# A change to a kernel

A Trainium2 kernel in raw Bass. Each change is traced through the code before it is run; then its result is given, and at the end why.

## The inputs

From the reference program:

~~~python
kernel_name = 'mk_metaformer_d2_conv_nchw96_r2_c54151'
~~~

The reference program's inputs, by name, type and shape:

~~~text
x: float32 [16, 48, 64, 64]
L0_conv_dw_w: float32 [4, 48, 1, 3, 3]
L0_conv_dw_b: float32 [4, 48]
L0_conv_pw_w: float32 [4, 48, 48, 1, 1]
L0_conv_pw_b: float32 [4, 48]
L0_conv_router_w: float32 [4, 48]
L0_conv_router_b: float32 [4]
L0_ffn_W1: float32 [192, 48]
L0_ffn_b1: float32 [192]
L0_ffn_W2: float32 [48, 192]
L0_ffn_b2: float32 [48]
L1_conv_ln_w: float32 [48]
L1_conv_ln_b: float32 [48]
L1_conv_in_w: float32 [4, 192, 48]
L1_conv_conv_w: float32 [4, 96, 4]
L1_conv_conv_b: float32 [4, 96]
L1_conv_xp_w: float32 [4, 38, 96]
L1_conv_dt_w: float32 [4, 96, 6]
L1_conv_dt_b: float32 [4, 96]
L1_conv_A_log: float32 [4, 96, 16]
L1_conv_Dp: float32 [4, 96]
L1_conv_out_w: float32 [4, 48, 96]
L1_ffn_W1: float32 [192, 48]
L1_ffn_b1: float32 [192]
L1_ffn_W2: float32 [48, 192]
L1_ffn_b2: float32 [48]
~~~

## The kernel

This version passes the check below. Parts that the changes do not touch are left out, as marked.

~~~python
from contextlib import ExitStack
import numpy as np
import concourse.bass as bass
from concourse import mybir
F32 = mybir.dt.float32
F16 = mybir.dt.float16
F8 = mybir.dt.float8e5
ALU = mybir.AluOpType
ACT = mybir.ActivationFunctionType
AXX = mybir.AxisListType.X
B, C, H, W = 16, 48, 64, 64
R = 2 * C
PX = H * W
PAIRS = B // 2
CH = 512
NCH = PX // CH
ROWS = CH // W
E = 4
# ... lines 19 to 21 left out
GRP = 32
GB = 4
NG = GRP // GB
ST = GRP * 2
QH = H // 2
L = QH * QH
DI = 2 * C
# ... lines 29 to 33 left out
BLK = 32
# ... lines 35 to 59 left out
def program(nc, a):
# ... lines 61 to 65 left out
    with ctx:
        ident = sb("ident", [128, 128])
        centre = sb("centre", [R, R])
# ... lines 69 to 72 left out
        sel_centre = sb("sel_centre", [128, 128])
# ... lines 74 to 104 left out
        st = sb("st", [128, 8, ST])
        nrm = sb("nrm", [128, 6, ST + 2])
        cb = sb("cb", [128, R])
        cb2 = sb("cb2", [128, R])
        x = sb("x", [R, PX])
        xd = sb("xd", [128, GRP, R])
        col = sb("col", [R, PX])
# ... lines 112 to 114 left out
        def cut(rows, n, dt=F32, at=None):
# ... lines 116 to 121 left out
        pix = cut(128, GRP * R).rearrange("p (g r) -> p g r", g=GRP)
        pix2 = cut(128, GRP * R).rearrange("p (g r) -> p g r", g=GRP)
# ... lines 124 to 128 left out
        xin = cut(R, PX)
# ... lines 130 to 169 left out
        ps = ctx.enter_context(nc.psum_tensor("ps", [128, 8, 512], F32))
        def two(b, rows=128):
            return ps[0:rows, b:b + 2, :].rearrange("p b n -> p (b n)")
# ... lines 173 to 205 left out
        hf_ready = sem("hf_ready")
# ... lines 207 to 209 left out
        yf_ready = sem("yf_ready")
        ffn_done = sem("ffn_done")
        centre_ready = sem("centre_ready")
        half_products = sem("half_products")
        pix_ps = sem("pix_ps")
        pix_act = sem("pix_act")
        pix_dve = sem("pix_dve")
        ln_act = sem("ln_act")
        ln_dve = sem("ln_dve")
        cen_ps = sem("cen_ps")
# ... lines 220 to 245 left out
        loads = [
            (ident[:], "ident"), (centre[:], "centre"), (average[:], "average"),
            (pool_mask[:], "pool_mask"), (dct_t[:], "dct_t"), (dct_i[:], "dct_i"),
            (sel_centre[:], "sel_centre"), (spread[:], "spread"), (gather[:], "gather"),
# ... lines 250 to 256 left out
        LN_FIRST, LN_PAIR = 3 * NCH, 3 * NCH
        T_IN, C_COL, T_ROW, C_ROW, T_NORM, T_OUT, C_INVH, T_BACK, C_INVW = range(9)
        NCR = GRP * R // 512
        SIZE = {s: NG for s in range(9)}
        SIZE[C_ROW] = NCR
        BY_ACT = [T_IN, C_COL, T_ROW, C_ROW, T_NORM, C_INVH, T_BACK]
        PS_PAIR = sum(SIZE.values())
        ACT_PAIR = sum(SIZE[s] for s in BY_ACT)
        def ps_before(s):
            return sum(SIZE[t] for t in range(s))
# ... lines 267 to 279 stand in the diff
        def image(t):
            return t.rearrange("p (h w) -> p h w", w=W)
        def taps_of(window, k):
            dy, dx = divmod(k, 3)
            return window[:, dy:dy + ROWS, dx:dx + W]
        def stream_parts(first, last):
            if first:
                return ("ffn0",) * NCH + ("norm",) * NCH
# ... lines 288 to 293 stand in the diff
            for slot in range(G):
                prep(slot, 0)
            first()
            for v in range(UNITS):
                for m in range(G):
# ... lines 299 to 302 left out
            last()
# ... lines 304 to 306 left out
        def settled(eng):
            eng.nop(nofuse=True)
        block = ctx.enter_context(nc.Block())
        @block.sync
        def _(sync):
            for dst, name in loads:
                sync.dma_start(dst, a[name]).then_inc(const_in, 16)
            sync.dma_start(xin, a["x"][0]).then_inc(x_in, 16)
            sync.wait_ge(xm_ready, NCH)
            sync.dma_start(xin, a["x"][1]).then_inc(x_in, 16)
            def pair(p, last):
                def shifted(v):
# ... lines 319 to 321 left out
                    for h in range(2):
                        sync.dma_start(xs[h * C:(h + 1) * C, i, PADL - h:XSW],
                                       xq[i * C:(i + 1) * C, q * L:q * L + XSW - PADL + h]).then_inc(xs_in[i], 16)
                def spread_delta(v, m):
# ... lines 326 to 328 left out
                    if m == 0:
                        sync.wait_ge(delta_out, (p * UNITS + v + 1) * 16)
                        settled(sync)
                    if v or m >= DBC:
                        sync.wait_ge(da_ready, n - DBC + 1)
                    sync.dma_start(dbc[:, m % DBC, :],
                                   a["dl"][v % 2][g * DG:(g + 1) * DG, :].rearrange("(o d) n -> o d n", o=1)
                                   .broadcast_to([NS, DG, L])).then_inc(dbc_in[m % DBC], 16)
                def load_window(t):
                    i = t % 2
                    if t >= 2:
                        sync.wait_ge(taps_ps, (p + 1) * NCH + t - 1)
                        settled(sync)
# ... lines 342 to 357 left out
                def conv(slot, v):
                    if not last and slot == SP_STORE and v:
                        store_mixed(v - 1)
                    if not last and slot == SP_LOAD and v + 1 < UNITS:
                        load_window(v + 1)
                if not last:
                    sync.wait_ge(ffn_done, p * 2 * NCH + NCH)
                    sync.dma_start(a["xsp"], x[:]).then_inc(x_spilled, 16)
                    sync.wait_ge(normed, p * LN_PAIR + LN_FIRST)
                    sync.dma_start(a["pn"], padded).then_inc(pn_out, 16)
                sync.wait_ge(xs_zero, p + 1)
                settled(sync)
                sync.wait_ge(pix_act, p * ACT_PAIR + act_before(C_INVH))
                if not last:
                    settled(sync)
# ... lines 373 to 375 left out
                if not last:
# ... lines 377 to 379 left out
                if not last:
                    store_mixed(NCH - 1)
                    for i in range(2):
                        sync.wait_ge(xm_out[i], (p + 1) * 16 * (NCH // 2))
                        settled(sync)
                    sync.dma_start(x[:], a["xsp"]).then_inc(x_back, 16)
                    sync.wait_ge(mo_copied, (p + 1) * 2 * QUADS)
                    sync.dma_start(xin, a["x"][p + 2]).then_inc(x_in, 16)
                    sync.wait_ge(pix_ps, p * PS_PAIR + ps_before(C_INVH))
                    sync.dma_start(col[:], a["xm"]).then_inc(xm_in, 16)
                for j in range(NCH):
                    sync.wait_ge(ffn_done, p * 2 * NCH + NCH + j + 1)
# ... lines 392 to 397 left out
                sync.wait_ge(out_stored[j], 16 * PAIRS)
        @block.tensor
        def _(pe):
            pe.wait_ge(const_in, CONST_IN)
            for q in range(QUADS):
# ... lines 403 to 409 stand in the diff
                        pe.wait_ge(squared, n + 1)
                        if not (parts[0] == "norm" and t - 1 < LN_DEPTH):
                            pe.wait_ge(logged, n - LN_DEPTH + 1)
                        pe.matmul(ps[0:R, LN_DEPTH + j % LN_DEPTH, :], average[:], sq[:, j % LN_DEPTH, :],
                                  start=True, stop=True).then_inc(averaged, 1)
                    if t < len(parts):
                        j, n = t % NCH, n0 + t
                        ready(t)
                        if not (parts[0] == "norm" and t < LN_DEPTH):
                            pe.wait_ge(normed, n - LN_DEPTH + 1)
                        pe.matmul(ps[0:R, j % LN_DEPTH, :], centre[:], src[parts[t]][:, j * CH:(j + 1) * CH],
                                  start=True, stop=True).then_inc(centred, 1)
                    if is_ffn(parts, t - 2):
                        j = t - 2
                        layer = int(parts[j] == "ffn1")
                        pe.wait_ge(normed, n0 + j + 1)
                        if j == 0:
                            ready(NCH - 1)
                        if j > 0:
                            pe.wait_ge(hf_ready, f0 + j)
                        settled(pe)
                        for b in range(3):
                            mm = pe.matmul(ps[:, 4 + b, :], w1[:, layer, b, :], xq8[:, j % 2, :],
                                           start=True, stop=True)
                        mm.then_inc(fc1_ready, 1)
                    if is_ffn(parts, t - 3):
                        j = t - 3
                        layer = int(parts[j] == "ffn1")
                        pe.wait_ge(h8_ready, f0 + j + 1)
                        if j > 0:
                            pe.wait_ge(yf_ready, f0 + j)
                        settled(pe)
                        for b in range(3):
                            mm = pe.matmul(ps[0:R, 7, :], w2[:, layer, b, :],
# ... lines 444 to 449 stand in the diff
            def turn(src, rows_in, rows_out, ready):
                for c in range(NG):
                    ready(c)
                    for g in range(GB):
                        mm = pe.transpose(ps[0:rows_out, c, g * rows_in:(g + 1) * rows_in],
                                          src(c * GB + g), ident[0:rows_in, 0:rows_in])
                    mm.then_inc(pix_ps, 1)
            def transform(src, mat, ready):
                for c in range(NG):
                    ready(c)
                    for g in range(GB):
                        mm = pe.matmul(ps[0:R, c, g * 128:(g + 1) * 128], src(c * GB + g), mat[:],
                                       start=True, stop=True)
                    mm.then_inc(pix_ps, 1)
            def first_ready(t):
                if t == 0:
                    pe.wait_ge(xm_ready, NCH)
# ... lines 467 to 473 stand in the diff
                if t < NCH:
                    if t >= 4:
                        pe.wait_ge(gelu_ready, t - 3)
                    for k in range(TAPS):
                        mm = pe.matmul(ps[0:R, t % 4, :], diag[:, k, :],
                                       taps_of(padded[:, t * ROWS:t * ROWS + ROWS + 2, :], k),
                                       start=(k == 0), stop=(k == TAPS - 1))
                    mm.then_inc(taps_ps, 1)
                if t >= 1:
                    j = t - 1
                    pe.wait_ge(gelu_ready, j + 1)
                    if j >= 4:
# ... lines 486 to 508 stand in the diff
                            pe.wait_ge(ln_dve, p * LN_DVE + step + c // (NG // 2))
                    return ready
                def all_by_act(stage):
                    def ready(c):
                        if c == 0:
                            pe.wait_ge(pix_act, p * ACT_PAIR + act_before(stage))
                    return ready
                transform(lambda g: pix[:, g, :], dct_t, by_half(D_MASKED))
                turn(lambda g: col[:, g * 128:(g + 1) * 128], R, 128, all_by_act(T_ROW))
                for c in range(NCR):
                    turned = -(-(c + 1) * 512 // (GB * R))
                    pe.wait_ge(pix_act, p * ACT_PAIR + act_before(T_ROW) + turned)
                    pe.matmul(ps[:, c, :], dct_t[:], flat(pix2)[:, c * 512:(c + 1) * 512], start=True,
                              stop=True).then_inc(pix_ps, 1)
                turn(lambda g: pix[:, g, :], 128, R, by_half(D_NORMED2))
                pe.wait_ge(pix_act, p * ACT_PAIR + act_before(C_INVH))
                settled(pe)
                def prep(slot, v):
# ... lines 527 to 529 left out
                    if slot == PE_XI:
# ... lines 531 to 535 left out
                        for c in range(2):
                            if c and v >= 2 and not last:
                                pe.wait_ge(pwb_ready, (p + 1) * NCH + v - 1)
                            for j in range(2):
                                mm = pe.matmul(ps[0:DI, 6 + c, :], w_in[:, q, j, :],
                                               xs[:, i, c * 512 + 2 * j:c * 512 + 2 * j + 512],
                                               start=(j == 0), stop=(j == 1))
                            mm.then_inc(xi_ps, 1)
# ... lines 544 to 572 left out
                def broadcast_u(v, m):
# ... lines 574 to 581 left out
                    rows = [slice((b + c) * BLK, (b + c + 1) * BLK) for c in range(2)]
                    pe.matmul(ps[:, bank, :], spread[rows[0], r, :], u[rows[0], i, 0:512],
                              start=True, stop=True)
                    pe.matmul(ps[:, bank + 1, :], spread[rows[1], r, :], u_low[rows[1], i, :],
# ... lines 586 to 593 left out
                def states(v, r):
                    pe.wait_ge(pr_ready, (p * UNITS + v) * G + TRIO * (r + 1))
                    for c in range(2):
                        for b in range(TRIO):
                            mm = pe.matmul(ps[b * BLK:(b + 1) * BLK, c, :], gather[:, r, :],
                                           hs[:, (r * TRIO + b) % HSS, c * 512:(c + 1) * 512],
                                           start=False, stop=(r == GPB - 1), skip_group_check=True)
                    mm.then_inc(y_acc, 1)
                def project(q, c, bank):
                    pe.wait_ge(yz_ready, p * UNITS + 2 * q + 2)
                    for i in range(2):
                        mm = pe.matmul(ps[0:R, bank, :], wo[:, q, i, :], yz[:, i, c * 512:(c + 1) * 512],
                                       start=(i == 0), stop=(i == 1))
                    mm.then_inc(mo_ready, 1)
# ... lines 608 to 624 left out
                def conv(slot, v):
                    if last:
                        return
                    if slot in CONV_TAPS:
# ... lines 629 to 636 left out
                        for k in CONV_TAPS[slot]:
                            mm = pe.matmul(ps[0:R, 7, :], diag[:, k, :], taps_of(win[:, v % 2], k),
                                           start=(k == 0), stop=(k == TAPS - 1), skip_group_check=True)
                        if k == TAPS - 1:
                            mm.then_inc(taps_ps, 1)
# ... lines 642 to 644 left out
                def final():
                    states(UNITS - 1, GPB - 1)
                    project(QUADS - 1, 0, 6)
                    if not last:
# ... lines 649 to 652 left out
                turn(lambda g: col[:, g * 128:(g + 1) * 128], R, 128, lambda c: None)
                transform(lambda g: xd[:, g, :], dct_i,
                          lambda c: pe.wait_ge(pix_dve, p * 2 * NG + c + 1))
                turn(lambda g: xq[:, g * 128:(g + 1) * 128], R, 128, all_by_act(T_BACK))
                transform(lambda g: pix[:, g, :], dct_i,
                          lambda c: pe.wait_ge(pix_act, p * ACT_PAIR + act_before(T_BACK) + c + 1))
                def ready(t):
                    if t < NCH:
                        pe.wait_ge(pix_dve, p * 2 * NG + NG + max(t + 1, 4))
                    if t == NCH:
                        pe.wait_ge(xm_in, (p + 1) * 16)
# ... lines 664 to 670 stand in the diff
        @block.scalar
        def _(act):
            act.wait_ge(const_in, CONST_IN)
            exp_table = lambda: act.preload_act_table_set("natural_log_exp_and_others")
# ... lines 675 to 681 stand in the diff
                        e = int(parts[t - 1] != "norm")
                        old = not (parts[0] == "norm" and t - 1 < LN_DEPTH)
                        act.wait_ge(averaged, n + 1)
                        if old:
                            act.wait_ge(rstd_ready, n - LN_DEPTH + 1)
                        act.activation(lnv[:, k, :], ps[0:R, LN_DEPTH + k, :], ACT.Ln,
                                       bias=eps[0:R, e:e + 1]).then_inc(logged, 1)
                        act.wait_ge(logged, n + 1)
                        if old:
                            act.wait_ge(normed, n - LN_DEPTH + 1)
                        act.activation(rstd[:, k, :], lnv[:, k, :], ACT.Exp, scale=-0.5).then_inc(rstd_ready, 1)
                    if t < len(parts):
                        k, n = t % LN_DEPTH, n0 + t
                        act.wait_ge(centred, n + 1)
                        if not (parts[0] == "norm" and t < LN_DEPTH):
                            act.wait_ge(averaged, n - LN_DEPTH + 1)
                        act.activation(sq[:, k, :], ps[0:R, k, :], ACT.Square).then_inc(squared, 1)
                    if is_ffn(parts, t - 2):
                        j = t - 2
                        act.wait_ge(fc1_ready, f0 + j + 1)
                        if j >= 2:
# ... lines 703 to 708 stand in the diff
            def evac(p, stage, dst, rows, cols):
                for c in range(SIZE[stage]):
                    act.wait_ge(pix_ps, p * PS_PAIR + ps_before(stage) + c + 1)
                    act.activation(dst[:, c * cols:(c + 1) * cols], ps[0:rows, c, 0:cols],
                                   ACT.Copy).then_inc(pix_act, 1)
            def evac_turned(p, stage, dst):
                turned = dst[:].rearrange("p (v u) -> p u v", u=W)
                for c in range(NG):
                    act.wait_ge(pix_ps, p * PS_PAIR + ps_before(stage) + c + 1)
# ... lines 718 to 724 stand in the diff
            for t in range(NCH + 1):
                if t < NCH:
                    act.wait_ge(taps_ps, t + 1)
                    if t >= 2:
                        act.wait_ge(pw_ps, t - 1)
                    act.activation(gel0[:, t % 2, :], ps[0:R, t % 4, :], ACT.Gelu,
                                   bias=sel_small[:, TAPS:TAPS + 1]).then_inc(gelu_ready, 1)
                if t >= 1:
                    j = t - 1
                    act.wait_ge(pw_ps, j + 1)
                    if j >= 2:
                        act.wait_ge(xm_ready, j - 1)
# ... lines 737 to 749 stand in the diff
                act.wait_ge(ln_dve, d0 + D_SUMS)
                act.activation(nrm[:, 1, :], nrm[:, 0, :], ACT.Ln, bias=eps[:, 0:1],
                               scale=1.0 / C).then_inc(ln_act, 1)
                act.activation(nrm[:, 3, :], nrm[:, 0, :], ACT.Ln).then_inc(ln_act, 1)
                act.wait_ge(ln_act, l0 + A_LOG_V)
                act.activation(nrm[:, 2, :], nrm[:, 1, :], ACT.Exp, scale=-0.5).then_inc(ln_act, 1)
                act.wait_ge(ln_act, l0 + A_LOG_S)
                act.activation(nrm[:, 4, :], nrm[:, 3, :], ACT.Exp, scale=0.5).then_inc(ln_act, 1)
                if not last:
                    router(p + 2)
                evac_turned(p, C_COL, col)
                evac(p, T_ROW, flat(pix2), 128, GB * R)
                evac(p, C_ROW, flat(xd[:]), 128, 512)
                for h in range(2):
                    act.wait_ge(ln_dve, d0 + D_CENTRED2 + h)
                    act.activation(halves(pix2)[h], halves(pix)[h], ACT.Square).then_inc(ln_act, 1)
                act.wait_ge(ln_dve, d0 + D_VAR2)
                act.activation(st[:, 2, :], st[:, 1, :], ACT.Ln, bias=eps[:, 1:2],
                               scale=1.0 / C).then_inc(ln_act, 1)
                act.wait_ge(ln_act, l0 + A_LOG2)
                act.activation(st[:, 3, :], st[:, 2, :], ACT.Exp, scale=-0.5).then_inc(ln_act, 1)
                xq4 = xq[:].rearrange("p (a b h w) -> p b w a h", a=2, b=2, h=QH)
                for c in range(NG):
                    act.wait_ge(pix_ps, p * PS_PAIR + ps_before(T_NORM) + c + 1)
                    w0 = 2 * GB * c
                    act.activation(xq4[:, w0 // QH, w0 % QH:w0 % QH + 2 * GB],
                                   ps[0:R, c, :].rearrange("p (w a h) -> p w a h", a=2, h=QH),
                                   ACT.Identity, bias=ln_wb[:, 1:2], scale=ln_wb[:, 0:1]).then_inc(pix_act, 1)
                def prep(slot, v):
# ... lines 779 to 815 left out
                    if slot in ACT_B:
# ... lines 817 to 820 left out
                        act.activation(part(bmat[:, i, :], c), ps[:, bank(c), :], ACT.Copy).then_inc(b_ready, 1)
# ... lines 822 to 824 left out
                    if slot in ACT_C:
# ... lines 826 to 829 left out
                        act.activation(part(cmat[:, i, :], c), ps[:, bank(c), :], ACT.Copy).then_inc(c_ready, 1)
# ... lines 831 to 843 left out
                def copy_out(q, c, bank):
                    act.wait_ge(mo_ready, 2 * (p * QUADS + q) + c + 1)
                    colq = col[:].rearrange("p (b w a h) -> p a b h w", a=2, b=2, w=QH)
                    act.activation(colq[:, q // 2, q % 2][:, c * (QH // 2):(c + 1) * (QH // 2), :],
                                   ps[0:R, bank, :].rearrange("p (h w) -> p h w", w=QH),
                                   ACT.Copy).then_inc(mo_copied, 1)
# ... lines 850 to 860 left out
                def conv(slot, v):
                    if last:
# ... lines 863 to 873 left out
                def final():
                    if not last:
                        mix_bias(NCH - 1)
                    copy_out(QUADS - 1, 0, 6)
                    copy_out(QUADS - 1, 1, 7)
# ... lines 879 to 885 stand in the diff
        @block.vector
        def _(dve):
            dve.wait_ge(const_in, CONST_IN)
            for f, r in ((w1f, w1[:]), (w2f, w2[:]), (b1f, b1q[:]), (b2f, b2q[:])):
                last = dve.tensor_copy(r, f, saturate=False)
            last.then_inc(dve_chain, 1)
# ... lines 892 to 895 left out
            dve.tensor_scalar(a_all[:], a_exp, -1.0, None, ALU.mult)
            dve.tensor_tensor(w_in[:], wi_raw, cw, ALU.mult)
            for q in range(QUADS):
                dve.tensor_scalar(dskip[:, q, :], ident[0:DI, 0:DI], small_all[:, q, KC + 2:KC + 3], None,
                                  ALU.mult)
            dve.wait_ge(setup_pe, 1)
            dve.tensor_copy(wdt_all[:], ps[0:DI, 0:QUADS, 0:DI]).then_inc(setup_dve, 1)
            dve.wait_ge(setup_dve, 1)
            base, steps = [1], [0]
            def link(ins):
# ... lines 906 to 912 stand in the diff
                        dve.wait_ge(fc2_ready, f0 + j + 1)
                        if j >= 2:
                            dve.wait_ge(yb_ready, f0 + j - 1)
                        dve.tensor_copy(yf[:, j % 2, :], ps[0:R, 7, :]).then_inc(yf_ready, 1)
                    if is_ffn(parts, t - 1):
                        j = t - 1
                        dve.wait_ge(rstd_ready, n0 + j + 1)
                        if j >= 2:
                            dve.wait_ge(fc1_ready, f0 + j - 1)
                        settled(dve)
                        dve.tensor_tensor(xq8[:, j % 2, :], ps[0:R, j % 2, :], rstd[:, j % 2, :],
                                          ALU.mult, saturate=False).then_inc(normed, 1)
                    elif t - 1 < len(parts):
                        j, n = (t - 1) % NCH, n0 + t - 1
                        if j == 0:
                            dve.wait_ge(borders, edged)
                        dve.wait_ge(rstd_ready, n + 1)
                        rows = padded[:, 1 + j * ROWS:1 + (j + 1) * ROWS, 1:1 + W]
                        dve.tensor_tensor(rows, image(ps[0:R, j % LN_DEPTH, :]), image(rstd[:, j % LN_DEPTH, :]),
                                          ALU.mult).then_inc(normed, 1)
                        dve.wait_ge(normed, n + 1)
                        ins = dve.reduce_sum(chunk_sums[:, j:j + 1], rows, mybir.AxisListType.XY)
                        if j == NCH - 1:
                            link(ins)
                    if is_ffn(parts, t - 2):
                        j = t - 2
                        layer = int(parts[j] == "ffn1")
                        dve.wait_ge(hf_ready, f0 + j + 1)
                        if j >= 2:
                            dve.wait_ge(h8_ready, f0 + j - 1)
# ... lines 943 to 946 left out
                    if is_ffn(parts, t - 4):
                        j = t - 4
                        layer = int(parts[j] == "ffn1")
                        dve.wait_ge(yf_ready, f0 + j + 1)
                        if j >= 2:
                            dve.wait_ge(ffn_done, f0 + j - 1)
                        dve.tensor_scalar(yb[:, j % 2, :], yf[:, j % 2, :], b2[:, layer:layer + 1], None,
                                          ALU.add).then_inc(yb_ready, 1)
                    if is_ffn(parts, t - 2):
                        j = t - 2
                        dve.wait_ge(hr_ready, 2 * (f0 + j + 1))
                        if j >= 2:
# ... lines 959 to 964 stand in the diff
                                  ALU.mult).then_inc(router_lhs, 1)
            def router_max(count):
                dve.wait_ge(logits_ready, count)
                link(dve.tensor_tensor(rt[:, 0, :], logits, router_b[:], ALU.add))
                link(dve.reduce_max(rs[:, 1:2], rt[:, 0, :], AXX))
                dve.tensor_scalar(rs[:, 0:1], rs[:, 1:2], -1.0, None, ALU.mult).then_inc(logit_max, 1)
            def router_choose(count):
                dve.wait_ge(exps_ready, count)
                link(dve.reduce_sum(rs[:, 2:3], rt[:, 1, :], AXX))
                link(dve.reciprocal(rs[:, 3:4], rs[:, 2:3]))
                link(dve.tensor_scalar(rt[:, 2, :], rt[:, 1, :], rs[:, 3:4], None, ALU.mult))
                link(dve.reduce_max(rs[:, 4:5], rt[:, 2, :], AXX))
                link(dve.tensor_scalar(rt[:, 3, :], rt[:, 2, :], rs[:, 4:5], None, ALU.is_equal))
                link(dve.tensor_tensor(rt[:, 4, :], rt[:, 3, :], rank[:], ALU.mult))
                link(dve.reduce_max(rs[:, 5:6], rt[:, 4, :], AXX))
                link(dve.tensor_scalar(rt[:, 5, :], rt[:, 4, :], rs[:, 5:6], None, ALU.is_equal))
                link(dve.tensor_scalar(rs[:, 6:7], rs[:, 4:5], 1e-8, None, ALU.add))
                link(dve.reciprocal(rs[:, 7:8], rs[:, 6:7]))
                link(dve.tensor_tensor(rs[:, 3:4], rs[:, 4:5], rs[:, 7:8], ALU.mult))
                for tab, out in ((tab_small, sel_small), (tab_pw, sel_pw)):
                    link(dve.tensor_scalar(out[:], tab[:, 0, :], rt[:, 5, 0:1], None, ALU.mult))
                    for e in range(1, E):
                        link(dve.scalar_tensor_tensor(out=out[:], in0=tab[:, e, :], scalar=rt[:, 5, e:e + 1],
                                                      in1=out[:], op0=ALU.mult, op1=ALU.add))
                dve.tensor_scalar(pw_gated[:], sel_pw[:], rs[:, 3:4], None, ALU.mult)
                dve.tensor_scalar(pw_bias[:], sel_small[:, TAPS + 1:TAPS + 2], rs[:, 3:4], None, ALU.mult)
                dve.tensor_tensor(diag, ident[0:R, 0:R].rearrange("p (o m) -> p o m", o=1)
# ... lines 992 to 1010 stand in the diff
                    link(dve.reduce_sum(half_st(0, h), rows(half(src, h)), AXX))
                    link(dve.tensor_scalar(half_st(1, h), half_st(0, h), 1.0 / C, None, ALU.mult))
                    dve.tensor_tensor(rows(half(pix, h)), rows(half(src, h)), spread_c(half_st(1, h)),
                                      ALU.subtract).then_inc(ln_dve, 1)
                def scale(k, h):
                    dve.tensor_tensor(rows(half(pix, h)), rows(half(pix, h)), spread_c(half_st(k, h)),
# ... lines 1017 to 1036 stand in the diff
                link(dve.reduce_sum(half_st(4, 1), rows(half(xd, 1)), AXX))
                if not last:
                    router_max(p + 2)
                dve.wait_ge(ln_act, a0 + A_ROOT)
                link(dve.tensor_tensor(nrm[:, 5, :], nrm[:, 2, :], nrm[:, 4, :], ALU.mult))
                link(dve.tensor_tensor(by_image(st[:, 5, :]), by_image(nrm[:, 5, 0:ST]),
                                       of_centre(nrm[:, 5, ST:ST + 2]), ALU.mult))
                link(dve.tensor_scalar(st[:, 6, :], st[:, 5, :], 1e-6, None, ALU.add))
                link(dve.reciprocal(st[:, 5, :], st[:, 6, :]))
                link(dve.tensor_tensor(st[:, 0, :], st[:, 4, :], nrm[:, 2, 0:ST], ALU.mult))
                link(dve.tensor_tensor(by_image(st[:, 1, :]), by_image(st[:, 0, :]),
                                       of_centre(nrm[:, 2, ST:ST + 2]), ALU.mult))
                link(dve.tensor_tensor(st[:, 6, :], st[:, 1, :], st[:, 5, :], ALU.mult))
                link(dve.scalar_tensor_tensor(out=st[:, 7, :], in0=st[:, 6, :], scalar=0.7,
                                              in1=nrm[:, 2, 0:ST], op0=ALU.is_ge, op1=ALU.mult))
                for h in range(2):
                    scale(7, h)
                if not last:
                    dve.wait_ge(x_spilled, (p + 1) * 16)
                    router_choose(p + 2)
                for h in range(2):
                    dve.wait_ge(pix_act, p * ACT_PAIR + act_before(C_ROW) + (h + 1) * NCR // 2)
                    subtract_mean(xd, h)
                for h in range(2):
                    dve.wait_ge(ln_act, a0 + A_SQUARE2 + h)
                    ins = dve.reduce_sum(half_st(1, h), rows(half(pix2, h)), AXX)
                ins.then_inc(ln_dve, 1)
                dve.wait_ge(ln_act, a0 + A_RSTD2)
# ... lines 1065 to 1071 left out
                def gate(v):
# ... lines 1073 to 1076 left out
                    dve.tensor_tensor(yz[:, v % 2, :], two(0, DI), sz[:, v % 2, :], ALU.mult).then_inc(yz_ready, 1)
                def step(v, m):
# ... lines 1079 to 1084 left out
                    dve.tensor_tensor(driven, driven, bmat[:, v % 2, :], ALU.mult).then_inc(bu_ready, 1)
# ... lines 1086 to 1089 left out
                    dve.tensor_tensor_scan(hs[:, m % HSS, :], da[:, m % DAS, :], driven, 0.0,
                                           ALU.mult, ALU.add).then_inc(h_ready, 1)
# ... lines 1092 to 1094 left out
                for c in range(NG):
                    dve.wait_ge(pix_ps, p * PS_PAIR + ps_before(T_OUT) + c + 1)
                    part = flat(xd[:])[:, c * GB * R:(c + 1) * GB * R]
                    dve.tensor_tensor(part, part, ps[:, c, 0:GB * R], ALU.add).then_inc(pix_dve, 1)
                if not last:
                    dve.wait_ge(x_back, (p + 1) * 16)
                for c in range(NG):
# ... lines 1102 to 1108 stand in the diff
            pair(PAIRS - 1, True)
        @block.gpsimd
        def _(pool):
            pool.wait_ge(setup_dve, 1)
            def edges():
                settled(pool)
                pool.memset(padded[:, 0:HP:HP - 1, :], 0.0).then_inc(borders, 1)
                pool.memset(padded[:, 1:1 + H, 0:HP:HP - 1], 0.0).then_inc(borders, 1)
            def ffn(layer, f0, stored):
                for j in range(NCH):
                    pool.wait_ge(yb_ready, f0 + j + 1)
                    if layer == 0 and stored is not None:
                        pool.wait_ge(out_stored[j], stored)
                    part = slice(j * CH, (j + 1) * CH)
                    pool.tensor_tensor(x[:, part], (x if layer else col)[:, part], yb[:, j % 2, :],
                                       ALU.add).then_inc(ffn_done, 1)
            edges()
            for j in range(NCH):
                pool.wait_ge(pwb_ready, j + 1)
                part = slice(j * CH, (j + 1) * CH)
                pool.tensor_tensor(col[:, part], xin[:, part], pwb0[:, j % 2, :], ALU.add).then_inc(xm_ready, 1)
            ffn(0, 0, None)
            def pair(p, last):
                pool.wait_ge(centre_ready, p + 1)
                for n, c in enumerate(IN_ORDER):
                    if c >= NG // 2:
                        groups = slice(c * GB, (c + 1) * GB)
                        pool.wait_ge(pix_act, p * ACT_PAIR + act_before(T_IN) + n + 1)
                        pool.tensor_tensor(xd[:, groups, :], pix[:, groups, :],
                                           cb[:].rearrange("p (o r) -> p o r", o=1)
                                           .broadcast_to([128, GB, R]), ALU.mult).then_inc(half_products, 1)
                pool.wait_ge(pix_act, p * ACT_PAIR + act_before(C_INVH))
                if not last:
                    settled(pool)
                    pool.wait_ge(pn_out, (p + 1) * 16)
                settled(pool)
                pool.memset(xs[:, :, 0:PADL], 0.0).then_inc(xs_zero, 1)
                def prep(slot, v):
                    V = p * UNITS + v
                    i = v % 2
                    if slot == POOL_U:
# ... lines 1150 to 1152 left out
                        pool.tensor_tensor(u[:, i, :], delta, xi[:, i, :], ALU.mult).then_inc(u_ready, 1)
                def step(v, m):
# ... lines 1155 to 1160 left out
                    pool.tensor_tensor(product, product, cmat[:, v % 2, :],
                                       ALU.mult).then_inc(pr_ready, 1)
# ... lines 1163 to 1167 left out
                def conv(slot, v):
                    if not last and slot == POOL_MIX and v:
                        mix(v - 1)
                scan_stage(prep, lambda: None, step, conv, lambda: None if last else mix(NCH - 1))
                if not last:
# ... lines 1173 to 1175 left out
                if not last:
# ... lines 1177 to 1185 left out
def constants():
    row = np.arange(R)
    same = (row[:, None] // C == row[None, :] // C).astype(np.float32)
# ... lines 1189 to 1200 left out
    return {
        "ident": np.eye(128, dtype=np.float32),
        "centre": np.eye(R, dtype=np.float32) - same / np.float32(C),
        "average": same / np.float32(C),
        "pool_mask": same / np.float32(PX),
        "dct_t": two_of(m.T), "dct_i": two_of(m),
        "sel_centre": sel,
# ... lines 1208 to 1212 left out
def layouts(v):
# ... lines 1214 to 1234 left out
    for l in range(2):
        a1, a2 = f[f"L{l}_ffn_W1"].T, f[f"L{l}_ffn_W2"].T
        for i in range(2):
            rows, cols = slice(i * C, (i + 1) * C), slice(i * rest, (i + 1) * rest)
# ... lines 1239 to 1285 left out
~~~

## The check

Each version is built for the chip and then run in the instruction-level simulator with its race detector on. The run must end, and the outputs must be finite and agree with the reference within bounds. A version can fail by a data race, a semaphore race, a deadlock, NaN or inf, wrong values, a read of memory that it has not written, or a refusal by the build. The simulator fills memory that was never written with NaN and refuses most reads of bytes that still belong to an earlier tile.

## Change 1, to the kernel above

~~~diff
--- before.py
+++ after.py
@@ -267,13 +267,13 @@
         def act_before(s):
             return sum(SIZE[t] for t in BY_ACT if t < s)
         IN_ORDER = (NG // 2,) + tuple(c for c in range(NG) if c != NG // 2)
-        centre_ps = ps[:, NG // 2, GB * R:(GB + 1) * R]
+        centre_ps = ps[:, 4, GB * R:(GB + 1) * R]
         logits = ps[0:R, 6, GB * R:GB * R + E]
         (D_SUMS, D_MASKED, _, D_CENTRED2, _, D_VAR2, D_NORMED2, _) = range(1, 9)
         A_SQUARE = 1
         (A_LOG_V, A_LOG_S, A_RSTD, A_ROOT, A_SQUARE2, _, A_LOG2, A_RSTD2) = range(NG + 1, NG + 9)
         LN_DVE, LN_ACT = 8, NG + 8
-        PROLOGUE, CHAIN = 24, 39
+        PROLOGUE, CHAIN = 27, 39
         XSL = 16 * 2
         def flat(t):
             return t.rearrange("p g r -> p (g r)")
@@ -288,6 +288,9 @@
             if last:
                 return ("ffn1",) * NCH
             return ("ffn1",) * NCH + ("ffn0",) * NCH + ("norm",) * NCH
+        def turned_in(parts, t):
+            n = t - len(parts) + 6
+            return n if "ffn0" in parts and 0 <= n < NG else None
         def is_ffn(parts, t):
             return 0 <= t < len(parts) and parts[t] != "norm"
         def scan_stage(prep, first, step, conv, last):
@@ -403,7 +406,28 @@
                 mm = pe.matmul(ps[0:DI, q, 0:DI], xp_dt[:, q, :], dt_w[:, q, :], start=True, stop=True)
             mm.then_inc(setup_pe, 1)
             pe.wait_ge(setup_dve, 1)
-            def stream(n0, f0, parts, ready, src):
+            def turn_in(P, n):
+                c = IN_ORDER[n]
+                if n == 0:
+                    pe.wait_ge(hf_ready, P * 2 * NCH + NCH)
+                if n == 3:
+                    pe.wait_ge(yf_ready, P * 2 * NCH + NCH)
+                if n >= 4:
+                    pe.wait_ge(pix_act, P * ACT_PAIR + act_before(T_IN) + n - 3)
+                    settled(pe)
+                    pe.wait_ge(ln_act, P * LN_ACT + A_SQUARE + n - 4)
+                    settled(pe)
+                pe.wait_ge(ffn_done, P * 2 * NCH + c + 1)
+                for g in range(GB):
+                    px = (c * GB + g) * 128
+                    mm = pe.matmul(ps[:, 4 + n % 4, g * R:(g + 1) * R], x[:, px:px + 128], centre[:],
+                                   start=True, stop=True)
+                mm.then_inc(pix_ps, 1)
+                if n == 1:
+                    pe.wait_ge(pix_act, P * ACT_PAIR + act_before(T_IN) + 1)
+                    pe.matmul(centre_ps, sel_centre[:], pix[:, GRP // 2, :], start=True,
+                              stop=True).then_inc(cen_ps, 1)
+            def stream(n0, f0, parts, ready, src, P):
                 for t in range(len(parts) + 3):
                     if 0 <= t - 1 < len(parts):
                         j, n = (t - 1) % NCH, n0 + t - 1
@@ -444,6 +468,8 @@
                                            h8[:, j % 2, b * CH:(b + 1) * CH],
                                            start=(b == 0), stop=(b == 2))
                         mm.then_inc(fc2_ready, 1)
+                    if turned_in(parts, t) is not None:
+                        turn_in(P, turned_in(parts, t))
             def router(count):
                 pe.wait_ge(router_lhs, count)
                 pe.matmul(logits, pool_lhs[:], router_w[:], start=True, stop=True).then_inc(logits_ready, 1)
@@ -467,7 +493,7 @@
                 if t == NCH:
                     pe.wait_ge(x_in, 32)
             pe.wait_ge(x_in, 16)
-            stream(0, 0, ("norm",) * NCH, lambda t: None, {"norm": xin})
+            stream(0, 0, ("norm",) * NCH, lambda t: None, {"norm": xin}, None)
             router(1)
             pe.wait_ge(expert_ready, 1)
             for t in range(NCH + 1):
@@ -486,23 +512,11 @@
                         pe.wait_ge(pwb_ready, j - 3)
                     pe.matmul(ps[0:R, 4 + j % 4, :], pw_gated[:], gel0[:, j % 2, :],
                               start=True, stop=True).then_inc(pw_ps, 1)
-            stream(NCH, 0, stream_parts(True, False), first_ready, {"ffn0": col, "norm": xin})
+            stream(NCH, 0, stream_parts(True, False), first_ready, {"ffn0": col, "norm": xin}, 0)
             def pair(p, last):
                 pe.wait_ge(normed, p * LN_PAIR + LN_FIRST)
-                pe.wait_ge(hf_ready, p * 2 * NCH + NCH)
-                for n, c in enumerate(IN_ORDER):
-                    pe.wait_ge(ffn_done, p * 2 * NCH + c + 1)
-                    for g in range(GB):
-                        px = (c * GB + g) * 128
-                        mm = pe.matmul(ps[:, c, g * R:(g + 1) * R], x[:, px:px + 128], centre[:],
-                                       start=True, stop=True)
-                    mm.then_inc(pix_ps, 1)
-                    if n == 1:
-                        pe.wait_ge(ln_act, p * LN_ACT + A_SQUARE)
-                        pe.matmul(centre_ps, sel_centre[:], pix[:, GRP // 2, :], start=True,
-                                  stop=True).then_inc(cen_ps, 1)
-                    if n == 2 and not last:
-                        router(p + 2)
+                if not last:
+                    router(p + 2)
                 def by_half(step):
                     def ready(c):
                         if c % (NG // 2) == 0:
@@ -664,7 +678,7 @@
                     if t == 2 * NCH:
                         pe.wait_ge(x_in, (p + 3) * 16)
                 stream(p * LN_PAIR + LN_FIRST, p * 2 * NCH + NCH, stream_parts(False, last), ready,
-                       {"ffn1": x, "ffn0": col, "norm": xin})
+                       {"ffn1": x, "ffn0": col, "norm": xin}, p + 1)
             with pe.Fori(0, PAIRS - 1) as p:
                 pair(p, False)
             pair(PAIRS - 1, True)
@@ -675,7 +689,13 @@
             exp_table()
             act.activation(a_exp, a_log, ACT.Exp).then_inc(setup_act, 1)
             act.wait_ge(setup_dve, 1)
-            def stream(n0, f0, parts):
+            chunk = lambda t, c: flat(t)[:, c * GB * R:(c + 1) * GB * R]
+            def turn_in(P, n):
+                c = IN_ORDER[n]
+                act.wait_ge(pix_ps, P * PS_PAIR + ps_before(T_IN) + n + 1)
+                act.activation(chunk(pix, c), ps[:, 4 + n % 4, 0:GB * R], ACT.Copy).then_inc(pix_act, 1)
+                act.activation(chunk(pix2, c), ps[:, 4 + n % 4, 0:GB * R], ACT.Square).then_inc(ln_act, 1)
+            def stream(n0, f0, parts, P):
                 for t in range(len(parts) + 2):
                     if 0 <= t - 1 < len(parts):
                         k, n = (t - 1) % LN_DEPTH, n0 + t - 1
@@ -703,6 +723,8 @@
                             act.wait_ge(hr_ready, 2 * (f0 + j - 1))
                         act.activation(hf[:, j % 2, :], ps[:, 4:7, :].rearrange("p b n -> p (b n)"),
                                        ACT.Copy).then_inc(hf_ready, 1)
+                    if turned_in(parts, t) is not None:
+                        turn_in(P, turned_in(parts, t))
             def router(count):
                 act.wait_ge(logit_max, count)
                 act.activation(rt[:, 1, :], rt[:, 0, :], ACT.Exp, bias=rs[:, 0:1]).then_inc(exps_ready, 1)
@@ -718,7 +740,7 @@
                     act.activation(turned[:, 2 * GB * c:2 * GB * (c + 1), :],
                                    ps[0:R, c, :].rearrange("p (u v) -> p u v", v=W),
                                    ACT.Copy).then_inc(pix_act, 1)
-            stream(0, 0, ("norm",) * NCH)
+            stream(0, 0, ("norm",) * NCH, None)
             router(1)
             act.preload_act_table(ACT.Gelu)
             act.wait_ge(expert_ready, 1)
@@ -737,13 +759,8 @@
                     act.activation(pwb0[:, j % 2, :], ps[0:R, 4 + j % 4, :], ACT.Identity,
                                    bias=pw_bias[:, 0:1]).then_inc(pwb_ready, 1)
             exp_table()
-            stream(NCH, 0, stream_parts(True, False))
+            stream(NCH, 0, stream_parts(True, False), 0)
             def pair(p, last):
-                chunk = lambda t, c: flat(t)[:, c * GB * R:(c + 1) * GB * R]
-                for n, c in enumerate(IN_ORDER):
-                    act.wait_ge(pix_ps, p * PS_PAIR + ps_before(T_IN) + n + 1)
-                    act.activation(chunk(pix, c), ps[:, c, 0:GB * R], ACT.Copy).then_inc(pix_act, 1)
-                    act.activation(chunk(pix2, c), ps[:, c, 0:GB * R], ACT.Square).then_inc(ln_act, 1)
                 l0 = p * LN_ACT
                 d0 = p * LN_DVE
                 halves = lambda t: [flat(t)[:, h * GRP * R // 2:(h + 1) * GRP * R // 2] for h in range(2)]
@@ -879,7 +896,7 @@
                 scan_stage(prep, first, step, conv, final)
                 evac_turned(p, C_INVH, xq)
                 evac(p, T_BACK, flat(pix), 128, GB * R)
-                stream(p * LN_PAIR + LN_FIRST, p * 2 * NCH + NCH, stream_parts(False, last))
+                stream(p * LN_PAIR + LN_FIRST, p * 2 * NCH + NCH, stream_parts(False, last), p + 1)
             with act.Fori(0, PAIRS - 1) as p:
                 pair(p, False)
             pair(PAIRS - 1, True)
@@ -906,7 +923,26 @@
                 steps[0] += 1
                 ins.then_inc(dve_chain, 1)
                 dve.wait_ge(dve_chain, base[0] + steps[0])
-            def stream(n0, f0, parts, edged):
+            rows = lambda t: t.rearrange("p g (i c) -> p (g i) c", c=C)
+            half = lambda t, h: t[:, h * (GRP // 2):(h + 1) * (GRP // 2), :]
+            half_st = lambda k, h: st[:, k, h * (ST // 2):(h + 1) * (ST // 2)]
+            sums_of_squares = lambda h: dve.reduce_sum(
+                nrm[:, 0, h * (ST // 2):(h + 1) * (ST // 2)], rows(half(pix2, h)), AXX)
+            def take_centre(P):
+                dve.wait_ge(cen_ps, P + 1)
+                dve.tensor_copy(cb[:], centre_ps).then_inc(centre_ready, 1)
+                dve.wait_ge(centre_ready, P + 1)
+                link(dve.tensor_tensor(cb2[:], cb[:], cb[:], ALU.mult))
+                dve.reduce_sum(nrm[:, 0, ST:ST + 2], cb2[:].rearrange("p (i c) -> p i c", c=C), AXX)
+            def sum_first_half(P):
+                dve.wait_ge(pix_act, P * ACT_PAIR + act_before(T_IN) + 1 + NG // 2)
+                link(dve.tensor_tensor(half(xd, 0), half(pix, 0),
+                                       cb[:].rearrange("p (o r) -> p o r", o=1)
+                                       .broadcast_to([128, GRP // 2, R]), ALU.mult))
+                link(dve.reduce_sum(half_st(4, 0), rows(half(xd, 0)), AXX))
+                dve.wait_ge(ln_act, P * LN_ACT + A_SQUARE + NG // 2)
+                sums_of_squares(0)
+            def stream(n0, f0, parts, edged, P):
                 for t in range(1, len(parts) + 4):
                     if is_ffn(parts, t - 4):
                         j = t - 4
@@ -959,6 +995,10 @@
                             dve.wait_ge(fc2_ready, f0 + j - 1)
                         settled(dve)
                         dve.tensor_copy(h8[:, j % 2, :], hr[:, j % 2, :], saturate=False).then_inc(h8_ready, 1)
+                    if turned_in(parts, t) == 3:
+                        take_centre(P)
+                    if turned_in(parts, t) == 6:
+                        sum_first_half(P)
             def router_pool():
                 link(dve.reduce_sum(pooled[:], chunk_sums[:], AXX))
                 dve.tensor_scalar(pool_lhs[:], pool_mask[:], pooled[:, 0:1], None,
@@ -992,19 +1032,16 @@
                                   .broadcast_to([R, TAPS, R]),
                                   sel_small[:, 0:TAPS].rearrange("p (t o) -> p t o", o=1)
                                   .broadcast_to([R, TAPS, R]), ALU.mult).then_inc(expert_ready, 1)
-            stream(0, 0, ("norm",) * NCH, 2)
+            stream(0, 0, ("norm",) * NCH, 2, None)
             router_pool()
             router_max(1)
             router_choose(1)
-            stream(NCH, 0, stream_parts(True, False), 2)
+            stream(NCH, 0, stream_parts(True, False), 2, 0)
             assert steps[0] == PROLOGUE, steps
             def pair(p, last):
                 base[0], steps[0] = p * CHAIN + 1 + PROLOGUE, 0
                 a0 = p * LN_ACT
-                rows = lambda t: t.rearrange("p g (i c) -> p (g i) c", c=C)
                 spread_c = lambda t: t.rearrange("p (s o) -> p s o", o=1).broadcast_to([128, t.shape[1], C])
-                half = lambda t, h: t[:, h * (GRP // 2):(h + 1) * (GRP // 2), :]
-                half_st = lambda k, h: st[:, k, h * (ST // 2):(h + 1) * (ST // 2)]
                 of_centre = lambda t: t.rearrange("p (o i) -> p o i", o=1).broadcast_to([128, GRP, 2])
                 by_image = lambda t: t.rearrange("p (g i) -> p g i", i=2)
                 def subtract_mean(src, h):
@@ -1017,20 +1054,6 @@
                                       ALU.mult).then_inc(ln_dve, 1)
                 if not last:
                     router_pool()
-                dve.wait_ge(cen_ps, p + 1)
-                dve.tensor_copy(cb[:], centre_ps).then_inc(centre_ready, 1)
-                dve.wait_ge(centre_ready, p + 1)
-                link(dve.tensor_tensor(cb2[:], cb[:], cb[:], ALU.mult))
-                dve.reduce_sum(nrm[:, 0, ST:ST + 2], cb2[:].rearrange("p (i c) -> p i c", c=C), AXX)
-                sums_of_squares = lambda h: dve.reduce_sum(
-                    nrm[:, 0, h * (ST // 2):(h + 1) * (ST // 2)], rows(half(pix2, h)), AXX)
-                dve.wait_ge(pix_act, p * ACT_PAIR + act_before(T_IN) + 1 + NG // 2)
-                link(dve.tensor_tensor(half(xd, 0), half(pix, 0),
-                                       cb[:].rearrange("p (o r) -> p o r", o=1)
-                                       .broadcast_to([128, GRP // 2, R]), ALU.mult))
-                link(dve.reduce_sum(half_st(4, 0), rows(half(xd, 0)), AXX))
-                dve.wait_ge(ln_act, a0 + A_SQUARE + NG // 2)
-                sums_of_squares(0)
                 dve.wait_ge(ln_act, a0 + NG)
                 sums_of_squares(1).then_inc(ln_dve, 1)
                 dve.wait_ge(half_products, (p + 1) * (NG // 2))
@@ -1102,7 +1125,7 @@
                     dve.wait_ge(pix_ps, p * PS_PAIR + ps_before(C_INVW) + c + 1)
                     part = x[:, c * 512:(c + 1) * 512]
                     dve.tensor_tensor(part, part, ps[0:R, c, :], ALU.add).then_inc(pix_dve, 1)
-                stream(p * LN_PAIR + LN_FIRST, p * 2 * NCH + NCH, stream_parts(False, last), 2 * (p + 2))
+                stream(p * LN_PAIR + LN_FIRST, p * 2 * NCH + NCH, stream_parts(False, last), 2 * (p + 2), p + 1)
                 assert last or steps[0] == CHAIN, steps
             with dve.Fori(0, PAIRS - 1) as p:
                 pair(p, False)
~~~

### Trace

1. Hunks in order.
- `centre_ps` is pinned to bank 4, columns 384:480 (NG = 8, so `NG // 2` was 4 too). `PROLOGUE` goes from 24 to 27.
- New `turned_in`: n = t − len(parts) + 6, for streams that contain "ffn0".
- PE `turn_in`: T_IN matmuls into bank `4 + n % 4`, columns 0:384; waits on `hf_ready`, `yf_ready`, `pix_act`, `ln_act`, `ffn_done`; at n = 1 the centre matmul and `cen_ps`.
- PE stream calls `turn_in`; the calls gain P; the old T_IN loop leaves `pair`, and `router(p + 2)` moves to its top.
- ACT `turn_in`: Copy to `pix`, Square to `pix2`, called inside the stream; old loop removed.
- DVE `take_centre` (n = 3) and `sum_first_half` (n = 6) move into the stream.

2. Loop reach. NCH = 8, IN_ORDER = (4,0,1,2,3,5,6,7). First stream: len 16, n = t − 10, so t = 10..17. PE runs t to 18, ACT to 17, DVE to 19; all eight n are reached. Middle stream: len 24, t = 18..25, ACT runs to 25. The last stream has no "ffn0" and no pair 8 follows. P = p + 1 is right.

3. Link count. Three links move into the stream: prologue 24 + 3 = 27. Each non-last pair loses three at its top and gains three in its stream, so CHAIN stays 39.

4. Counter order. T_IN is stage 0; its `pix_ps`, `pix_act` and `ln_act` increments still come after all of pair P−1's on the same engine and before pair P's next stage. The totals are unchanged, and each counter keeps one incrementing engine.

5. Banks 4 to 7 against the FFN. The last ffn0 chunk in the middle stream is j = 15: fc1 at t = 17, fc2 at t = 18. With f0 = 16p + 8, `hf_ready` after j = 15 is 16p + 24 = P·16 + 8, the wait at n = 0, so banks 4 to 6 have been read by ACT. Bank 7 is first written at n = 3 after `yf_ready >= P*16+8`, DVE's last copy out of bank 7 (DVE t = 19). First stream: both values are 8. Norm chunks use `centre` and `average` banks below `2 * LN_DEPTH`; DVE's `j % 2` on `rstd` matches LN_DEPTH = 2, banks 0 to 3. Reuse at n ≥ 4 waits for Copy and Square of n − 4: `ln_act >= 1 + n − 4`. Closed for ACT.

6. Deadlock question at n = 0, first stream, PE t = 10: `ffn_done >= 5` needs `yb_ready` 5, made at DVE t = 8. At n = 7 (c = 7), `ffn_done >= 8` needs DVE t = 11. DVE t = 11 needs `rstd_ready` of chunk 10, ACT t = 11, after ACT's turn n = 0, after PE t = 10. No cycle. DVE t = 13 `take_centre` needs `cen_ps` from PE t = 11, which needs nothing of ACT or DVE later than t = 10. DVE t = 16 needs `pix_act >= 5` and `ln_act >= 5`, ACT t = 14. PE t = 14 needs `normed` of chunk 12 (DVE t = 13). All waits point backwards, so the run proceeds.

7. Bank 4 and `centre_ps`. The centre matmul at n = 1 now waits `pix_act >= 1` (Copy of n = 0 done); the removed line was `pe.wait_ge(ln_act, p * LN_ACT + A_SQUARE)`, which covered the Square too. ACT issues the Square of bank 4, columns 0:384, right after the Copy. The centre matmul writes bank 4, columns 384:480, all 128 partitions. Is it ordered after that Square? PE's earlier waits at t = 11: `squared` of chunk 10 comes from ACT t = 10 before its `turn_in`; `normed` of chunk 9 (DVE t = 10) needs `rstd_ready` of chunk 9, also ACT t = 10 before `turn_in`; `ffn_done >= 1` is older. None covers the Square. After `pix_act` reaches 1, PE issues the matmul at once while ACT runs the 384-column Square on bank 4. The Trainium skill, "PSUM — Partial Sum Buffer", states that two engines on one bank and quadrant collide even at disjoint columns. This is an unordered TensorE write against a ScalarE read, on every pair, first with P = 0.

8. Second bank-4 question: DVE reads `centre_ps` in `take_centre` at its t = 13; PE writes bank 4 again at n = 4, t = 14, columns 0:384. PE's n = 4 waits are `pix_act`, `ln_act`, `ffn_done >= 4`. PE t = 14 waits `normed` of chunk 12, incremented at DVE t = 13 before `take_centre`. `centre_ready` is not waited for by PE. ACT's increments up to n = 3 depend on `normed` values no later than chunk 10. So the DVE copy is unordered with the PE write at n = 4: a second bank conflict. The bytes are disjoint and `start=True` clears bits, not data, so `cb` keeps its value.

9. Router on bank 6. `logits` is columns 384:388 of bank 6; `router(p + 2)` now opens `pair` after n = 6 wrote bank 6 (t = 16 in the first stream). It waits `router_lhs`, made after DVE's stream ends, which includes `normed` of chunk 15, after `rstd_ready` at ACT t = 16, issued before ACT's turn n = 6. So ACT's Copy and Square of n = 6 are not covered by a wait; a third possible bank conflict, later in the run.

10. SBUF lifetimes. `pix` and `pix2` are cut from the shared area and are now written during the stream. `pix` is last read by PE's C_INVW transform, which ends before PE's T_IN matmuls, as matmuls complete in order. Whether `pix`/`pix2` overlap `xin`, `padded` or FFN buffers is set in lines 112 to 169, left out. `xd` half 0 is written at DVE t = 24, after the previous transform read it, ordered through `pix_dve` and `pix_ps` waits. `cb` is rewritten after the pool's products, which DVE awaited through `half_products`. `st[:,4]` and `nrm[:,0]` are not used by the stream. `x` chunk c is read after `ffn_done` of ffn0 chunk c.

11. Operand legality. The instructions are the old ones with a new bank index; `chunk`, `rows`, `half` are defined earlier in the same closure. P is a loop expression only inside waits. The build should accept it.

12. Weighing. Counts, deadlock and values hold. The first fault met is step 7, at n = 1 of the first stream, where the wait on `ln_act` was replaced by `pix_act` and nothing orders the centre matmul with the Square on bank 4; steps 8 and 9 follow. The bytes are disjoint, so a detector working on addresses alone would let all three through and the values would be right; the check counts bank conflicts as races. The forecast is a PSUM bank conflict.

Verdict before the run: it fails with a data race (chance of passing: 35 in 100).

### Result

The version failed with a data race.

~~~text
PsumBankConflict: PSUM bank conflict (core 0): PE WRITE(ps) and the earlier Activation READ(ps) both use PSUM bank 4, partitions 0-31, and nothing orders them: the earlier instruction is Activation instruction #83 and engine PE is only synchronized with Activation instructions through #82.
Prior Instruction I-4973 : ACT Activation out=[dt.float32@arena_set+8964:[[30300, 128], [1, 384]]] in=[dt.float32@ps_set+2048:[[4096, 128], [1, 384]], 0, 1, 0] func=ActivationFunctionType.Square  update:S[ln_act]++1
Current Instruction I-1345 :  PE Matmult wait:S[pix_act]>=1 out=[dt.float32@ps_set+2432:[[4096, 128], [1, 96]]] in=[dt.float32@arena_set+5892:[[30300, 128], [1, 96]], dt.float32@sel_centre_set:[[128, 128], [1, 128]]] start_tensor_calc=True stop_tensor_calc=True tile_size=(128, 128) tile_position=(0, 0)  update:S[cen_ps]++1
~~~

## Trying a fix

Step 7 found it: `centre_ps` in bank 4 is written after `pix_act>=1`, Activation #82, while the Square, #83, still reads bank 4. Waiting on `ln_act` orders both. Steps 8 and 9 name the same slip at `n == 4` and `router(p + 2)`; both get waits.

~~~diff
--- before.py
+++ after.py
@@ -416,4 +416,7 @@
                     pe.wait_ge(pix_act, P * ACT_PAIR + act_before(T_IN) + n - 3)
                     settled(pe)
+                    if n == 4:
+                        pe.wait_ge(centre_ready, P + 1)
+                        settled(pe)
                     pe.wait_ge(ln_act, P * LN_ACT + A_SQUARE + n - 4)
                     settled(pe)
@@ -425,5 +428,5 @@
                 mm.then_inc(pix_ps, 1)
                 if n == 1:
-                    pe.wait_ge(pix_act, P * ACT_PAIR + act_before(T_IN) + 1)
+                    pe.wait_ge(ln_act, P * LN_ACT + A_SQUARE)
                     pe.matmul(centre_ps, sel_centre[:], pix[:, GRP // 2, :], start=True,
                               stop=True).then_inc(cen_ps, 1)
@@ -517,4 +520,6 @@
                 pe.wait_ge(normed, p * LN_PAIR + LN_FIRST)
                 if not last:
+                    pe.wait_ge(ln_act, p * LN_ACT + A_SQUARE + 6)
+                    settled(pe)
                     router(p + 2)
                 def by_half(step):
~~~

The Square of `n = 0` now precedes the centre matmul, the `cb` copy precedes bank 4's reuse, and the Square of `n = 6` precedes the logits. No increment changes. The new `centre_ready` wait at PE t = 14 looks back to DVE t = 13, which needs only PE t = 13 and earlier, so no cycle forms. The remaining risk is `pix` or `pix2` overlapping a stream buffer in the left-out lines. Chance of passing: 77 in 100.

The patched version passed the check.

The run confirms that the patched order satisfies the check; it was not run on a chip. The patch cures the reported conflict with the `ln_act` wait at n = 1. The other two waits supply order that steps 8 and 9 found missing, but no run tested either hunk alone.

## Why change 1 failed

The deciding rule is in the Trainium skill, "PSUM — Partial Sum Buffer": two engines on one bank × quadrant collide even at disjoint columns. That page measured error 1004 and wrong reads, so on a chip the run could end with that error and wrong data whenever the two overlap in time. The old code shared bank `NG // 2` in the same way, protected by `pe.wait_ge(ln_act, p * LN_ACT + A_SQUARE)`, which fires only once the Square completes.

The trace in hindsight. Step 7 decided it, naming the swapped wait and the exact pair. Step 8 is wrong in two details, though its conflict stands. ACT's Copy at n = 3 waits for `pix_ps` from PE t = 13, which has already waited for `normed` of chunk 11, so chunk 10 is not the bound; chunk 11 still precedes `take_centre`. Disjoint bytes also do not show that `cb` keeps its value on a chip, nor that the values would be right there, as step 12 says, since colliding reads can return wrong data.

The result settles step 12's doubt: the detector reports bank conflicts at disjoint columns. Neither of the further conflicts, in steps 8 and 9, was itself reported. Step 5 inferred LN_DEPTH = 2 from `j % 2`, since its definition is left out, and step 10 left the overlap of `pix` and `pix2` to left-out lines; the patch touches neither.

To carry over. When matmuls are moved onto a PSUM bank that another engine uses, or a wait before them is swapped, list every read and write of that bank by another engine in the quadrants that the matmuls write, at any columns. Check that each is ordered with the matmuls, directly or through other waits, and that a wait on an engine's earlier instruction does not stand in for its last one.
